# A change to a kernel

A Trainium2 kernel in Tile for eight cores. Each change is traced through the code before it is run; then its result is given, and at the end why.

## The inputs

From the reference program:

~~~python
kernel_name = 'mk_vit_tower_postln_d1_tok_img512_r4_fbab72'
~~~

The reference program's inputs, by name, type and shape, before any split over the cores:

~~~text
x: bfloat16 [64, 84, 84, 3]
L0_tok_conv_w: bfloat16 [16, 16, 15, 128]
L0_tok_conv_b: bfloat16 [128]
L0_tok_gamma: bfloat16 [128]
L0_tok_beta: bfloat16 [128]
L0_tok_dense_w: bfloat16 [128, 128]
L0_tok_dense_b: bfloat16 [128]
L0_attn_K1_w: bfloat16 [128, 128]
L0_attn_K1_b: bfloat16 [128]
L0_attn_Q1_w: bfloat16 [128, 128]
L0_attn_K2_w: bfloat16 [128, 128]
L0_attn_K2_b: bfloat16 [128]
L0_attn_Q2_w: bfloat16 [128, 128]
L0_attn_V_w: bfloat16 [128, 128]
L0_attn_lambda_q1: bfloat16 [8, 1]
L0_attn_lambda_k1: bfloat16 [8, 1]
L0_attn_lambda_q2: bfloat16 [8, 1]
L0_attn_lambda_k2: bfloat16 [8, 1]
L0_attn_gn_w: bfloat16 [128]
L0_attn_gn_b: bfloat16 [128]
L0_attn_out_w: bfloat16 [128, 128]
L0_attn_out_b: bfloat16 [128]
L0_ffn_gfc1_w: bfloat16 [128, 128]
L0_ffn_gfc1_b: bfloat16 [128]
L0_ffn_gfc2_w: bfloat16 [8, 128]
L0_ffn_gfc2_b: bfloat16 [8]
L0_ffn_W1: bfloat16 [512, 128]
L0_ffn_b1: bfloat16 [512]
L0_ffn_W2: bfloat16 [128, 512]
L0_ffn_b2: bfloat16 [128]
L0_ffn_ln_g: bfloat16 [128]
L0_ffn_ln_b: bfloat16 [128]
L0_ffn_tv_W1: bfloat16 [8, 512, 128]
L0_ffn_tv_b1: bfloat16 [8, 512]
L0_ffn_tv_W2: bfloat16 [8, 128, 512]
L0_ffn_tv_b2: bfloat16 [8, 128]
L0_ffn_tv_ln_g: bfloat16 [8, 128]
L0_ffn_tv_ln_b: bfloat16 [8, 128]
~~~

## The kernel

This version passes the check below.

~~~python
import contextlib
import concourse.bass as bass
from concourse import mybir
from concourse.libnrt import PhysicalAddress
from concourse.replica_groups import logical_to_physical_core_id
from concourse.kernels.custom_comms.operand import get_peer_info
BF = mybir.dt.bfloat16
F32 = mybir.dt.float32
ACT = mybir.ActivationFunctionType
ALU = mybir.AluOpType
AX = mybir.AxisListType
def input_shard_spec():
    c8 = ("core_a", "core_b", "hbm")
    return {"x": (c8, None, None, None), "L0_ffn_tv_W1": (c8, None, None), "L0_ffn_tv_W2": (c8, None, None)}
def _t(h):
    return h[tuple(slice(None) for _ in h.shape)]
def _d(h, offset, dims):
    return bass.AP(_t(h).tensor, offset, [list(d) for d in dims])
def kernel(tc, ins, outs):
    nc = tc.nc
    I = lambda n: ins[n]
    out = outs[0]
    with tc.sbuf_pool(name="sb", bufs=1) as sb, tc.psum_pool(name="ps", bufs=1) as ps:
        ncnt = [0]
        def S(shape, dt, name):
            return sb.tile(shape, dt, name=name)
        def PB(bank, shape, dt, name):
            ncnt[0] += 1
            return ps.tile(shape, dt, name=f"{name}_{ncnt[0]}", offset=2048 * bank)
        def after(*ins):
            es = contextlib.ExitStack()
            for i in ins:
                es.enter_context(tc.issue_after(i.ins))
            return es
        nc.scalar.preload_act_table_set("natural_log_exp_and_others")
        xt = S([40, 5 + 18 * 252], BF, "xt")
        onesq = S([128, 512], BF, "onesq")
        nc.vector.memset(onesq[:], 1.0)
        nc.vector.memset(xt[0:8, 0:257], 0.0)
        wc = S([128, 2, 5, 384], BF, "wc")
        nc.sync.dma_start(out=xt[8:40, 2:4541], in_=_d(I("x"), 15 * 252 - 3, [[4032, 4], [21168, 8], [1, 4539]]))
        nc.sync.dma_start(out=xt[0:8, 257:4541], in_=_d(I("x"), 0, [[21168, 8], [1, 4284]]))
        wb = S([96, 5, 384], BF, "wb")
        for h in range(2):
            nc.sync.dma_start(
                out=wc[:, h, :, :],
                in_=_d(I("L0_tok_conv_w"), h * 128 * 1920, [[1920, 128], [1, 1920]]),
            )
        nc.sync.dma_start(out=wb[:], in_=_d(I("L0_tok_conv_w"), 5 * 16 * 1920, [[1920, 96], [1, 1920]]))
        xq = S([40, 2, 18, 54], BF, "xq")
        xqc = S([40, 3 * 972 + 64], BF, "xqc")
        nc.vector.memset(xqc[:, 2916:2980], 0.0)
        wrm = PB(7, [128, 512], F32, "wrm")
        for i in range(8):
            nc.tensor.matmul(wrm[:], onesq[:, 0:128], onesq[:], start=True, stop=True)
        ident = S([128, 128], BF, "ident")
        nc.gpsimd.memset(ident[:], 1.0)
        nc.gpsimd.affine_select(out=ident[:], in_=ident[:], compare_op=ALU.is_equal, fill=0.0, base=0,
                                pattern=[[-1, 128]], channel_multiplier=1)
        PBASE = 56
        pm = S([128, 336], BF, "pm")
        nc.vector.memset(pm[:], 0.0)
        nc.vector.tensor_copy(
            pm[:, PBASE:PBASE + 144].rearrange("p (a b) -> p a b", a=8)[:, :, 0:16],
            ident[:].rearrange("p (a b) -> p a b", a=8),
        )
        zt = S([128, 8, 32], BF, "zt")
        qt = [S([128, 8, 32], BF, f"qt{g}") for g in range(2)]
        vbd = S([128, 8, 2, 4, 16], BF, "vbd")
        at = [S([128, 2, 2, 4, 32], BF, f"at{T}") for T in range(2)]
        nc.vector.memset(zt[:], 0.0)
        for g in range(2):
            nc.vector.memset(qt[g][:], 0.0)
        nc.vector.memset(vbd[:], 0.0)
        for T in range(2):
            nc.vector.memset(at[T][:], 0.0)
        vec = S([8, 128], BF, "vec")
        for i, n in enumerate(["L0_tok_dense_b", "L0_attn_out_b", "L0_tok_conv_b", "L0_tok_gamma", "L0_tok_beta",
                               "L0_attn_gn_w", "L0_attn_gn_b", "L0_ffn_gfc1_b"]):
            nc.gpsimd.dma_start(out=vec[i:i + 1, :], in_=_d(I(n), 0, [[128, 1], [1, 128]]))
        wn = S([128, 8, 128], BF, "wn")
        wnames = ["L0_attn_Q1_w", "L0_attn_Q2_w", "L0_attn_K1_w", "L0_attn_K2_w", "L0_attn_V_w", "L0_attn_out_w", "L0_ffn_gfc1_w"]
        dw = S([128, 128], BF, "dw")
        nc.sync.dma_start(out=dw[:], in_=_t(I("L0_tok_dense_w")))
        for i, n in enumerate(wnames):
            nc.sync.dma_start(out=wn[:, i, :], in_=_t(I(n)))
        nc.sync.dma_start(out=wn[0:8, 7, :], in_=_t(I("L0_ffn_gfc2_w")))
        w1n = S([128, 2, 4, 128], BF, "w1n")
        w2n = S([128, 2, 512], BF, "w2n")
        nc.sync.dma_start(out=w1n[:, 0, :, :], in_=_d(I("L0_ffn_tv_W1"), 0, [[512, 128], [1, 512]]))
        nc.sync.dma_start(out=w2n[:, 0, :], in_=_d(I("L0_ffn_tv_W2"), 0, [[512, 128], [1, 512]]))
        nc.sync.dma_start(out=w1n[:, 1, :, :], in_=_d(I("L0_ffn_W1"), 0, [[512, 128], [1, 512]]))
        nc.sync.dma_start(out=w2n[:, 1, :], in_=_t(I("L0_ffn_W2")))
        cen = S([128, 128], BF, "cen")
        nc.gpsimd.tensor_scalar_add(cen[:], ident[:], -1.0 / 128.0)
        kbrow = S([1, 8, 2, 16], BF, "kbrow")
        for m, n in enumerate(["L0_attn_K1_b", "L0_attn_K2_b"]):
            nc.gpsimd.dma_start(out=kbrow[:, :, m, :], in_=_d(I(n), 0, [[128, 1], [16, 8], [1, 16]]))
        lamr = S([1, 4, 8], BF, "lamr")
        for i, n in enumerate(["L0_attn_lambda_q1", "L0_attn_lambda_q2", "L0_attn_lambda_k1", "L0_attn_lambda_k2"]):
            nc.gpsimd.dma_start(out=lamr[:, i, :], in_=_d(I(n), 0, [[8, 1], [1, 8]]))
        tvb1 = S([8, 512], BF, "tvb1")
        tvb2 = S([9, 128], BF, "tvb2")
        b1r = S([1, 512], BF, "b1r")
        gb2c = S([8, 1], BF, "gb2c")
        gb2r = S([1, 8], BF, "gb2r")
        lnt = S([9, 2, 128], BF, "lnt")
        nc.gpsimd.dma_start(out=gb2r[:], in_=_d(I("L0_ffn_gfc2_b"), 0, [[8, 1], [1, 8]]))
        nc.gpsimd.dma_start(out=gb2c[:], in_=_d(I("L0_ffn_gfc2_b"), 0, [[1, 8], [1, 1]]))
        nc.sync.dma_start(out=tvb1[:], in_=_t(I("L0_ffn_tv_b1")))
        nc.sync.dma_start(out=b1r[:], in_=_d(I("L0_ffn_b1"), 0, [[512, 1], [1, 512]]))
        nc.sync.dma_start(out=tvb2[0:8, :], in_=_t(I("L0_ffn_tv_b2")))
        nc.sync.dma_start(out=tvb2[8:9, :], in_=_d(I("L0_ffn_b2"), 0, [[128, 1], [1, 128]]))
        for i, (a, b) in enumerate([("L0_ffn_tv_ln_g", "L0_ffn_ln_g"), ("L0_ffn_tv_ln_b", "L0_ffn_ln_b")]):
            nc.sync.dma_start(out=lnt[0:8, i, :], in_=_t(I(a)))
            nc.sync.dma_start(out=lnt[8:9, i, :], in_=_d(I(b), 0, [[128, 1], [1, 128]]))
        mrow = S([1, 2, 8, 2, 8], BF, "mrow")
        nc.gpsimd.memset(mrow[:], 0.0)
        mv_ = mrow[:].rearrange("p m a b c -> p m (a b c)").rearrange("p m (a t d) -> p m a t d", a=4, t=2)
        for m in range(2):
            nc.gpsimd.memset(mv_[:, m, :, m, :], 1.0)
        kbd = [S([128, 2, 200], BF, f"kbd{g}") for g in range(2)]
        hones = S([128, 64], BF, "hones")
        nc.gpsimd.memset(hones[:], 0.0)
        for a in range(4):
            nc.gpsimd.memset(hones[32 * a:32 * a + 32, 16 * a:16 * a + 16], 1.0)
        gmat = S([128, 128], F32, "gmat")
        nc.gpsimd.memset(gmat[:], 0.0)
        for g in range(4):
            nc.gpsimd.memset(gmat[32 * g:32 * g + 32, 32 * g:32 * g + 32], 1.0 / 800.0)
        epst = S([128, 2], F32, "epst")
        nc.vector.memset(epst[:, 0:1], 1e-3)
        nc.vector.memset(epst[:, 1:2], 1e-5)
        gx = S([9, 25, 8], BF, "gx")
        nc.gpsimd.memset(gx[:], 1.0)
        coef = S([9, 128], F32, "coef")
        nc.gpsimd.memset(coef[:], 0.03)
        nc.gpsimd.affine_select(out=coef[:], in_=coef[:], compare_op=ALU.is_ge, fill=1.0 - 8 * 0.03, base=7,
                                pattern=[[0, 128]], channel_multiplier=-1)
        lnf = S([9, 2, 128], F32, "lnf")
        nc.gpsimd.tensor_copy(lnf[:], lnt[:])
        onef = S([1, 128], F32, "onef")
        nc.gpsimd.memset(onef[:], 1.0)
        xb = xt[:].ap[0][0]
        for j in range(2):
            nc.vector.tensor_copy(xq[:, j], bass.AP(xt[:].tensor, 2 + 48 * j, [[xb, 40], [252, 18], [1, 54]]))
            if j == 0:
                nc.vector.memset(xq[:, 0, :, 0:3], 0.0)
        for j in (3, 4, 2):
            d_ = xqc[:, (j - 2) * 972:(j - 1) * 972].rearrange("p (c r x) -> p c r x", c=3, r=18)
            s_ = bass.AP(xt[:].tensor, 2 + 48 * j, [[xb, 40], [1, 3], [252, 18], [3, 18]])
            if j == 2:
                nc.vector.tensor_copy(d_, s_)
            else:
                nc.scalar.activation(d_, s_, ACT.Copy)
        R0, GR = [-1, 10, 6], [7, 7, 4]
        xka = S([128, 5, 200], BF, "xka")
        xkb = S([128, 4, 200], BF, "xkb")
        xp = PB(0, [128, 2, 1024], BF, "xp")
        def xtr(j, t):
            g, c = divmod(t, 3)
            r, n = R0[g] + 1, GR[g]
            m = 18 * n
            if j < 2:
                src = bass.AP(xq[:].tensor, j * 972 + r * 54 + c, [[xq[:].ap[0][0], 40], [3, m]])
            else:
                m = 128
                k = (j - 2) * 972 + c * 324 + r * 18
                src = xqc[:, k:k + 128]
            bk, tt = (0, t) if t < 5 else (1, t - 5)
            nc.tensor.transpose(xp[0:m, bk, tt * 200 + j * 40:tt * 200 + j * 40 + 40], src, ident[0:40, 0:40])
        SH = [(0, 0), (0, -1), (0, 1), (-1, 0), (1, 0)]
        fp = [PB(4 + g, [128, 384], F32, "fp") for g in range(3)]
        we = [S([128, 384], BF, f"we{g}") for g in range(3)]
        M = [128, 128, 72]
        P0 = [0, 8, 5]
        WS = [wc[:, 0], wc[:, 1], wb[:]]
        for j in (0, 1, 3, 2, 4):
            for t in range(9):
                xtr(j, t)
        nc.vector.tensor_copy(xka[0:126, 0:5, :], xp[0:126, 0, 0:1000].rearrange("p (t c) -> p t c", t=5))
        nc.scalar.activation(xkb[0:126, 0:1, :], xp[0:126, 1, 0:200].rearrange("p (t c) -> p t c", t=1), ACT.Copy)
        nc.scalar.activation(xkb[0:72, 1:4, :], xp[0:72, 1, 200:800].rearrange("p (t c) -> p t c", t=3), ACT.Copy)
        for g in range(3):
            k = 96 if g == 2 else 128
            for i, (a, b) in enumerate(SH):
                off = PBASE + (R0[g] - P0[g] - a) * 18 - 1 - b
                nc.tensor.matmul(fp[g][0:M[g], :], pm[0:k, off:off + M[g]], WS[g][:, i, :], start=(i == 0), stop=(i == 4))
            if g == 1:
                nc.vector.tensor_copy(we[g][0:M[g]], fp[g][0:M[g]])
            else:
                nc.scalar.activation(we[g][0:M[g]], fp[g][0:M[g]], ACT.Copy)
        cp = PB(3, [128, 512], F32, "cp")
        nc.tensor.matmul(cp[:, 272:280], vec[:], ident[0:8, 0:8], start=True, stop=True)
        cf = S([128, 8], F32, "cf")
        nc.vector.tensor_copy(cf[:], cp[:, 272:280])
        yp = PB(7, [128, 200], F32, "yp")
        for t in range(9):
            g, c = divmod(t, 3)
            K = 18 * GR[g]
            xk = xka[0:K, t, :] if t < 5 else xkb[0:K, t - 5, :]
            nc.tensor.matmul(yp[:], we[g][0:K, c * 128:c * 128 + 128], xk, start=(t == 0), stop=(t == 8))
        yb = S([128, 8, 25], BF, "yb")
        ypv = yp[:].rearrange("p (j i b) -> p b i j", j=5, i=5)
        ybv = yb[:].rearrange("p b (i j) -> p b i j", i=5)
        nc.vector.tensor_scalar_add(ybv, ypv, cf[:, 2:3])
        yc = PB(4, [128, 200], F32, "yc")
        nc.tensor.matmul(yc[:], cen[:], yb[:].rearrange("p b s -> p (b s)"), start=True, stop=True)
        sq = S([128, 200], BF, "sq")
        nc.scalar.activation(sq[:], yc[:], ACT.Square)
        wp = PB(2, [128, 8, 128], BF, "wp")
        for i in range(4):
            nc.tensor.transpose(wp[:, i, :], wn[:, i, :], ident[:])
        dwp = PB(0, [128, 128], BF, "dwp")
        nc.tensor.transpose(dwp[:], dw[:], ident[:])
        wqk = S([128, 2, 8, 2, 16], BF, "wqk")
        for u in range(2):
            nc.vector.tensor_copy(wqk[:, u].rearrange("p h m d -> p m h d"), wp[:, 2 * u:2 * u + 2, :].rearrange("p m (h d) -> p m h d", h=8))
        dwT = S([128, 128], BF, "dwT")
        nc.scalar.activation(dwT[:], dwp[:], ACT.Copy)
        colb = S([128, 8], BF, "colb")
        nc.scalar.activation(colb[:], cp[:, 272:280], ACT.Copy)
        wcp = PB(1, [128, 512], F32, "wcp")
        pe_w = nc.tensor.matmul(wcp[:], dwT[:], wqk[:].rearrange("p u h m d -> p (u h m d)"), start=True, stop=True)
        wcq = S([128, 2, 2, 128], BF, "wcq")
        nc.vector.tensor_scalar_mul(wcq[:, 0].rearrange("p g d -> p (g d)"), wcp[:, 0:256], cf[:, 3:4])
        nc.vector.tensor_scalar_mul(wcq[:, 1].rearrange("p g d -> p (g d)"), wcp[:, 256:512], cf[:, 3:4])
        with after(pe_w):
            vp = PB(5, [128, 200], F32, "vp")
            nc.tensor.matmul(vp[:], onesq[:, 0:128], sq[:], start=True, stop=True)
        rs1 = S([128, 200], F32, "rs1")
        nc.scalar.activation(rs1[:], vp[:], ACT.Ln, bias=epst[:, 0:1], scale=1.0 / 128.0)
        ac_x = nc.scalar.activation(rs1[:], rs1[:], ACT.Exp, scale=-0.5)
        yn = S([128, 200], BF, "yn")
        nc.vector.tensor_mul(yn[:], yc[:], rs1[:])
        wd = S([128, 128], BF, "wd")
        nc.gpsimd.tensor_scalar_mul(wd[:], dw[:], cf[:, 3:4])
        nc.tensor.matmul(cp[:, 290:291], dw[:], colb[:, 4:5], start=True, stop=True)
        zb = S([128, 1], F32, "zb")
        nc.vector.tensor_add(zb[:], cp[:, 290:291], cf[:, 0:1])
        zbb = S([128, 1], BF, "zbb")
        nc.vector.tensor_copy(zbb[:], zb[:])
        w_ = wqk[:].rearrange("p u h m d -> p (u h m d)")
        for g in range(2):
            nc.tensor.matmul(cp[:, 284 + g:285 + g], w_[:, g * 128:g * 128 + 128], zbb[:], start=True, stop=True)
            nc.tensor.matmul(cp[:, 286 + g:287 + g], w_[:, 256 + g * 128:384 + g * 128], zbb[:], start=True, stop=False)
            nc.tensor.matmul(cp[:, 286 + g:287 + g], kbrow[:].rearrange("p h m d -> p (h m d)")[:, g * 128:g * 128 + 128], onesq[0:1, 0:1], start=False, stop=True)
        for m in range(2):
            nc.tensor.matmul(cp[:, 288 + m:289 + m], mrow[:, m].rearrange("p a b c -> p (a b c)"), onesq[0:1, 0:1], start=True, stop=True)
        qkc = S([128, 6], F32, "qkc")
        nc.vector.tensor_copy(qkc[:], cp[:, 284:290])
        kbm = S([128, 2], F32, "kbm")
        nc.vector.tensor_scalar_mul(kbm[:], qkc[:, 4:6], qkc[:, 3:4])
        qk = [PB(6 + g, [128, 2, 200], F32, f"qk{g}") for g in range(2)]
        for g in range(2):
            for u in range(2):
                pe_k = nc.tensor.matmul(qk[g][:, u, :], wcq[:, u, g, :], yn[:], start=True, stop=True)
        dv_k = nc.vector.tensor_scalar_add(qt[0][:, :, 0:25], qk[0][:, 0, :].rearrange("p (b s) -> p b s", b=8), qkc[:, 0:1])
        nc.scalar.activation(qt[1][:, :, 0:25], qk[1][:, 0, :].rearrange("p (b s) -> p b s", b=8), ACT.Identity, bias=qkc[:, 1:2])
        for m in range(2):
            dv_k = nc.vector.tensor_scalar(kbd[0][:, m, :], qk[0][:, 1, :], qkc[:, 2:3], qkc[:, 4 + m:5 + m], op0=ALU.add, op1=ALU.mult)
            ac_q = nc.scalar.activation(kbd[1][:, m, :], qk[1][:, 1, :], ACT.Identity, bias=kbm[:, m:m + 1], scale=qkc[:, 4 + m:5 + m])
        with after(pe_k, ac_q, dv_k):
            zp = PB(0, [128, 200], F32, "zp")
            nc.tensor.matmul(zp[:], wd[:], yn[:], start=True, stop=True)
            nc.vector.tensor_scalar_add(zt[:, :, 0:25], zp[:].rearrange("p (b s) -> p b s", b=8), zb[:, 0:1])
            nc.tensor.transpose(wp[:, 4, :], wn[:, 4, :], ident[:])
            wp2 = PB(0, [128, 3, 128], BF, "wp2")
            for i in range(5, 7):
                nc.tensor.transpose(wp2[:, i - 5, :], wn[:, i, :], ident[:])
            nc.tensor.transpose(wp2[:, 2, 0:8], wn[0:8, 7, :], ident[0:8, 0:8])
            wrest = S([128, 392], BF, "wrest")
            ac_v = nc.scalar.activation(wrest[:, 0:128], wp[:, 4, :], ACT.Copy)
            wv, wo, wg1, wg2 = wrest[:, 0:128], wrest[:, 128:256], wrest[:, 256:384], wrest[:, 384:392]
        sp = PB(4, [128, 4, 512], F32, "sp")
        for T in range(2):
            for i4 in range(4):
                b = T * 4 + i4
                for hg in range(2):
                    for a in range(4):
                        o_ = sp[32 * i4:32 * i4 + 32, a, T * 100 + hg * 50:T * 100 + hg * 50 + 50]
                        pe_s = nc.tensor.matmul(o_, qt[hg][32 * a:32 * a + 32, b, :],
                                         kbd[hg][32 * a:32 * a + 32, :, b * 25:b * 25 + 25],
                                         start=True, stop=True, tile_position=(32 * a, 32 * i4))
        with after(pe_s):
            vps = PB(2, [128, 8, 2, 16], F32, "vps")
            for b in range(8):
                for a in range(4):
                    nc.tensor.matmul(vps[32 * a:32 * a + 32, b], zt[:, b, :],
                                     wv.rearrange("p (g a d) -> p a g d", g=2, a=4)[:, a], start=True, stop=True)
            for a in range(4):
                e = slice(32 * a, 32 * a + 32)
                nc.scalar.activation(vbd[e, :, :, a, :], vps[e], ACT.Copy)
        def smax(T):
            sv = sp[:, :, T * 100:T * 100 + 100].rearrange("p a (g k) -> p a g k", k=25)
            mx = S([128, 4, 4, 1], F32, f"mx{T}")
            nc.vector.tensor_reduce(out=mx[:, :, :, 0], in_=sv, op=ALU.max, axis=AX.X)
            e0 = S([128, 4, 4, 25], F32, f"e0{T}")
            nc.vector.tensor_sub(e0[:], sv, mx[:].to_broadcast([128, 4, 4, 25]))
            return nc.scalar.activation(at[T][:, :, :, :, 0:25].rearrange("p g m a k -> p a (g m) k"), e0[:], ACT.Exp, scale=0.25)
        smax(0)
        ac_e1 = smax(1)
        wown = S([128, 8, 128], BF, "wown")
        wbase = S([128, 8, 128], BF, "wbase")
        wall = S([128, 8, 8, 128], BF, "wall")
        def fw_transpose(u, w, bank):
            tw = PB(bank, [128, 4, 128], F32 if w else BF, "tw")
            for ft in range(4):
                if w == 0:
                    nc.tensor.transpose(tw[:, ft, :], w1n[:, u, ft, :], ident[:])
                else:
                    nc.tensor.matmul(tw[:, ft, :], w2n[:, u, :].rearrange("p (f t) -> p t f", t=4)[:, ft, :], cen[:], start=True, stop=True)
            return tw
        nc.vector.tensor_copy(wown[:, 0:4], fw_transpose(0, 0, 0)[:])
        with after(ac_v):
            nc.scalar.activation(wown[:, 4:8], fw_transpose(0, 1, 1)[:], ACT.Copy)
        with tc.collective(replica_groups=[list(range(8))], shared_outs=[wall[:]], sems=1) as cc:
            (recv,) = cc.sems
            inc = cc.remote_dma_broadcast_einops(wall[:].rearrange("p e w d -> p e (w d)"), wown[:].rearrange("p w d -> p (w d)"),
                                                 remote_sem=recv, repeat="R p f -> S p R f")
            cc.wait_inc(recv, inc, acquire=[wall[:]])
        lmul = S([1, 2, 8], F32, "lmul")
        nc.gpsimd.tensor_mul(lmul[:], lamr[:, 0:2, :], lamr[:, 2:4, :])
        lexp = S([1, 2, 8], F32, "lexp")
        with after(ac_q):
            nc.scalar.activation(lexp[:], lmul[:], ACT.Exp)
        lneg = S([1, 8, 1], F32, "lneg")
        nc.gpsimd.tensor_sub(lneg[:, :, 0], lexp[:, 1, :], lexp[:, 0, :])
        nc.gpsimd.tensor_scalar_add(lneg[:], lneg[:], -0.2)
        l16 = S([1, 8, 16], F32, "l16")
        nc.gpsimd.tensor_copy(l16[:], lneg[:].to_broadcast([1, 8, 16]))
        gb2f = S([8, 1], F32, "gb2f")
        nc.gpsimd.tensor_copy(gb2f[:], gb2c[:])
        tvm = S([9, 2], F32, "tvm")
        tvb2c = S([9, 128], BF, "tvb2c")
        with after(dv_k):
            nc.vector.tensor_reduce(out=tvm[:, 0:1], in_=tvb2[:], op=ALU.add, axis=AX.X)
        nc.gpsimd.tensor_scalar_mul(tvm[:, 1:2], tvm[:, 0:1], 1.0 / 128.0)
        nc.gpsimd.tensor_scalar_sub(tvb2c[:], tvb2[:], tvm[:, 1:2])
        with after(pe_s):
            nc.tensor.matmul(cp[:, 0:128], dwT[:], cen[:], start=True, stop=True)
            nc.tensor.matmul(cp[:, 128:256], wn[:, 5, :], cen[:], start=True, stop=True)
            for ft in range(4):
                nc.tensor.matmul(cp[:, 300 + ft:301 + ft], b1r[:].rearrange("p (f t) -> p t f", t=4)[:, ft, :], onesq[0:1, 0:1], start=True, stop=True)
            nc.tensor.matmul(cp[:, 305:313], onesq[0:1, 0:128], gb2r[:], start=True, stop=True)
            nc.scalar.activation(wrest[:, 128:392], wp2[:].rearrange("p i d -> p (i d)")[:, 0:264], ACT.Copy)
            nc.tensor.matmul(cp[:, 316:317], wo, colb[:, 6:7], start=True, stop=True)
            c1 = S([128, 1], F32, "c1")
            nc.vector.tensor_add(c1[:], cp[:, 316:317], cf[:, 1:2])
            c2 = S([128, 1], BF, "c2")
            nc.vector.tensor_add(c2[:], c1[:], zb[:])
            nc.tensor.matmul(cp[:, 304:305], cen[:], c2[:], start=True, stop=True)
            nc.tensor.matmul(cp[:, 313:314], l16[:].rearrange("p a b -> p (a b)"), onef[:, 0:1], start=True, stop=True)
            lc = S([128, 14], F32, "lc")
            nc.vector.tensor_copy(lc[:], cp[:, 300:314])
        o = S([128, 8, 25], F32, "o")
        st = S([128, 2, 8], F32, "st")
        acs = []
        def attn(T, *prev):
            i_ = slice(4 * T, 4 * T + 4)
            tp = PB(T, [128, 4, 128], BF, f"tp{T}")
            with after(*prev):
                for q in range(4):
                    nc.tensor.transpose(tp[:, q, :], at[T][:].rearrange("p g m a k -> p (g m) (a k)")[:, q, :], ident[:])
            att = S([128, 2, 2, 128], BF, f"att{T}")
            nc.vector.tensor_copy(att[:].rearrange("p g m q -> p (g m q)"), tp[:].rearrange("p m q -> p (m q)"))
            atv = att[:].rearrange("p g m (i q) -> p g m i q", i=4)
            op = PB(2 + T, [128, 2, 2, 4, 32], F32, f"op{T}")
            for hg in range(2):
                h = slice(64 * hg, 64 * hg + 64)
                nc.tensor.matmul(op[h, 1, :, :, 0:25], hones[:], atv[:, hg, :, :, 0:25], start=True, stop=True)
            for hg in range(2):
                h = slice(64 * hg, 64 * hg + 64)
                for i4 in range(4):
                    pe_o = nc.tensor.matmul(op[h, 0, :, i4, 0:25], vbd[:, T * 4 + i4, hg].rearrange("p a d -> p (a d)"),
                                     atv[:, hg, :, i4, 0:25], start=True, stop=True)
            rS = S([128, 2, 4, 25], F32, f"rS{T}")
            nc.scalar.activation(rS[:], op[:, 1, :, :, 0:25], ACT.Ln)
            acs.append(nc.scalar.activation(rS[:], rS[:], ACT.Exp, scale=-1.0))
            ow = S([128, 2, 4, 25], F32, f"ow{T}")
            nc.vector.tensor_mul(ow[:], op[:, 0, :, :, 0:25], rS[:])
            nc.vector.scalar_tensor_tensor(o[:, i_], ow[:, 1], lc[:, 13:14], ow[:, 0], op0=ALU.mult, op1=ALU.add)
            osq = S([128, 4, 25], F32, f"osq{T}")
            nc.scalar.activation(osq[:], o[:, i_], ACT.Square)
            nc.vector.tensor_reduce(out=st[:, 0, i_], in_=o[:, i_], op=ALU.add, axis=AX.X)
            nc.vector.tensor_reduce(out=st[:, 1, i_], in_=osq[:], op=ALU.add, axis=AX.X)
            return pe_o
        attn(0)
        pe_o = attn(1)
        with after(acs[0]):
            wdC = S([128, 128], BF, "wdC")
            nc.scalar.activation(wdC[:], cp[:, 0:128], ACT.Copy, scale=cf[:, 3:4])
            wosC = S([128, 128], BF, "wosC")
            nc.scalar.activation(wosC[:], cp[:, 128:256], ACT.Copy, scale=cf[:, 5:6])
        with after(acs[1], pe_o):
            nc.scalar.activation(wbase[:, 0:4], fw_transpose(1, 0, 1)[:], ACT.Copy)
        with after(pe_o):
            lp = PB(7, [128, 256], F32, "lp")
            nc.tensor.matmul(lp[:], coef[:], lnf[:].rearrange("p a b -> p (a b)"), start=True, stop=True)
            lng = S([128, 2, 128], F32, "lng")
            nc.scalar.activation(lng[:].rearrange("p a b -> p (a b)"), lp[:], ACT.Copy)
        gp = PB(4, [128, 16, 1], F32, "gp")
        pe_gp = nc.tensor.matmul(gp[:, :, 0], gmat[:], st[:].rearrange("p a b -> p (a b)"), start=True, stop=True)
        gv = S([128, 8], F32, "gv")
        nc.scalar.activation(gv[:], gp[:, 0:8, 0], ACT.Square)
        nc.vector.tensor_sub(gv[:], gp[:, 8:16, 0], gv[:])
        grs = S([128, 8, 1], F32, "grs")
        nc.scalar.activation(grs[:, :, 0], gv[:], ACT.Ln, bias=epst[:, 1:2])
        ac_g = nc.scalar.activation(grs[:], grs[:], ACT.Exp, scale=-0.5)
        oc = S([128, 8, 25], F32, "oc")
        nc.vector.tensor_sub(oc[:], o[:], gp[:, 0:8, :].to_broadcast([128, 8, 25]))
        on = S([128, 25, 8], BF, "on")
        nc.vector.tensor_mul(on[:].rearrange("p s b -> p b s"), oc[:], grs[:].to_broadcast([128, 8, 25]))
        hx = S([128, 25, 8], BF, "hx")
        hxf = hx[:].rearrange("p s b -> p (s b)")
        rp = PB(6, [128, 200], F32, "rp")
        nc.tensor.matmul(rp[:], wdC[:], yn[:].rearrange("p (b s) -> p s b", b=8), start=True, stop=False)
        pe_rp = nc.tensor.matmul(rp[:], wosC[:], on[:].rearrange("p s b -> p (s b)"), start=False, stop=True)
        s2 = S([128, 200], BF, "s2")
        nc.scalar.activation(s2[:], rp[:], ACT.Square, bias=lc[:, 4:5])
        v2 = PB(5, [128, 200], F32, "v2")
        pe_v2 = nc.tensor.matmul(v2[:], onesq[:, 0:128], s2[:], start=True, stop=True)
        r2 = S([128, 200], F32, "r2")
        nc.scalar.activation(r2[:], v2[:], ACT.Ln, bias=epst[:, 1:2], scale=1.0 / 128.0)
        nc.scalar.activation(r2[:], r2[:], ACT.Exp, scale=-0.5)
        nc.vector.scalar_tensor_tensor(hxf, rp[:], lc[:, 4:5], r2[:], op0=ALU.add, op1=ALU.mult)
        G = S([128, 8, 8], BF, "G")
        xg = S([128, 8, 25, 8], BF, "xg")
        def gscale(dst, src, e0=0, e1=8):
            n = e1 - e0
            s_ = bass.AP(src.tensor, src.offset, [[src.ap[0][0], 128], [0, n], [8, 25], [1, 8]])
            g_ = bass.AP(G[:].tensor, 8 * e0, [[G[:].ap[0][0], 128], [8, n], [0, 25], [1, 8]])
            return nc.vector.tensor_mul(dst[:, e0:e1], s_, g_)
        gh = PB(7, [128, 200], F32, "gh")
        pe_gh = nc.tensor.matmul(gh[:], wg1, hxf, start=True, stop=True)
        ghr = S([128, 25, 8], F32, "ghr")
        ac_gh = nc.scalar.activation(ghr[:].rearrange("p s b -> p (s b)"), gh[:], ACT.Relu, bias=cf[:, 7:8])
        ghs = S([128, 8], F32, "ghs")
        nc.vector.tensor_reduce(out=ghs[:], in_=ghr[:].rearrange("p s b -> p b s"), op=ALU.add, axis=AX.X)
        pr = S([128, 8, 8], BF, "pr")
        wg2b = bass.AP(wrest[:].tensor, 384, [[wrest[:].ap[0][0], 128], [1, 8], [0, 8]])
        ghsb = bass.AP(ghs[:].tensor, 0, [[ghs[:].ap[0][0], 128], [0, 8], [1, 8]])
        nc.vector.tensor_mul(pr[:], wg2b, ghsb)
        ghb = S([128, 8], BF, "ghb")
        nc.gpsimd.tensor_copy(ghb[:], ghs[:])
        gq = PB(4, [128, 128], F32, "gq")
        pe_gq = nc.tensor.matmul(gq[:, 0:64], onesq[:, 0:128], pr[:].rearrange("p e b -> p (e b)"), start=True, stop=True)
        nc.tensor.matmul(gq[0:8, 64:72], wg2, ghb[:], start=True, stop=True)
        gb = bass.AP(lc[:].tensor, 5, [[lc[:].ap[0][0], 128], [1, 8], [0, 8]])
        nc.vector.scalar_tensor_tensor(G[:], gq[:, 0:64].rearrange("p (e b) -> p e b", e=8), 1.0 / 25.0, gb, op0=ALU.mult, op1=ALU.add)
        for e0, e1 in [(0, 2), (2, 4), (4, 8)]:
            dv_x = gscale(xg[:], hx[:], e0, e1)
        gqb = bass.AP(gq[:].tensor, gq[:].offset + 64, [[gq[:].ap[0][0], 8], [0, 25], [1, 8]])
        nc.scalar.activation(gx[0:8], gqb, ACT.Identity, bias=gb2f[:, 0:1], scale=1.0 / 25.0)
        with after(pe_gh, ac_gh):
            nc.scalar.activation(wbase[:, 4:8], fw_transpose(1, 1, 1)[:], ACT.Copy)
        gxf = gx[:].rearrange("p s b -> p (s b)")
        H = [(0, 128), (128, 200)]
        hl = [S([128, 128], F32, f"hl{u}") for u in range(2)]
        mine = [S([128, 128], BF, "mine0"), S([72, 128], BF, "mine1")]
        hr = S([128, 4, 200], BF, "hr")
        hg_ = [S([128, 8, 25, 8], BF, f"hg{ft}") for ft in range(4)]
        FB = [0, 5, 4, 1]
        def warm(n):
            w = PB(2, [128, 128], F32, "w")
            for _ in range(n):
                nc.tensor.matmul(w[:], onesq[:, 0:128], onesq[:, 0:128], start=True, stop=True)
        with after(pe_gp, ac_g):
            warm(2)
        with after(pe_rp):
            warm(4)
        with after(pe_v2):
            warm(10)
        with after(pe_gh):
            warm(4)
        with after(pe_gq, dv_x):
            hqp = PB(6, [128, 2, 128], F32, "hqp")
            for u in range(2):
                n = H[u][1] - H[u][0]
                nc.tensor.matmul(hqp[0:n, u, :], hxf[:, slice(*H[u])], ident[:], start=True, stop=True)
                nc.vector.tensor_add(hl[u][0:n], hqp[0:n, u, :], lng[0:n, 1, :])
            warm(3)
        def f1(ft):
            fps = PB(FB[ft], [128, 200], F32, f"f1{ft}")
            with after(pe_gq):
                nc.tensor.matmul(fps[:], wbase[:, ft, :], hxf, start=True, stop=False)
            for e in range(8):
                nc.tensor.matmul(fps[:], wall[:, e, ft, :], xg[:, e].rearrange("p s b -> p (s b)"), start=False, stop=False)
            nc.tensor.matmul(fps[:], tvb1[:].rearrange("p (f t) -> p t f", t=4)[:, ft, :], gxf[0:8], start=False, stop=True)
            nc.scalar.activation(hr[:, ft, :], fps[:], ACT.Relu, bias=lc[:, ft:ft + 1])
            src = hr[:, ft, :]
            gscale(hg_[ft][:], src)
        fo = [PB(2 + u, [H[u][1] - H[u][0], 128], F32, f"fo{u}") for u in range(2)]
        def f2(u, ft):
            h = slice(*H[u])
            if ft == 0:
                with after(pe_gq):
                    nc.tensor.matmul(fo[u][:], hxf[:, h], cen[:], start=True, stop=False)
                nc.tensor.matmul(fo[u][:], gxf[:, h], tvb2c[:], start=False, stop=False)
            nc.tensor.matmul(fo[u][:], hr[:, ft, h], wbase[:, 4 + ft, :], start=False, stop=False)
            for e in range(8):
                nc.tensor.matmul(fo[u][:], hg_[ft][:, e].rearrange("p s b -> p (s b)")[:, h], wall[:, e, 4 + ft, :],
                                 start=False, stop=(ft == 3 and e == 7))
        for ft in range(4):
            f1(ft)
        for u in range(2):
            for ft in range(4):
                f2(u, ft)
        def rstd(varap, name):
            r = S([varap.shape[0], 1], F32, name)
            nc.scalar.activation(r[:], varap, ACT.Ln, bias=epst[0:varap.shape[0], 1:2])
            nc.scalar.activation(r[:], r[:], ACT.Exp, scale=-0.5)
            return r
        def stats(src, n, name):
            s6 = S([n, 6], F32, name + "s")
            nc.vector.bn_stats(s6[:], src)
            mv = S([n, 2], F32, name + "m")
            nc.vector.bn_aggr(mv[:], s6[:])
            return mv
        def ln34(u):
            n = H[u][1] - H[u][0]
            s3 = S([n, 128], F32, f"s3{u}")
            r = S([n, 1], F32, f"r3{u}")
            nc.scalar.activation(s3[:], fo[u][:], ACT.Square, accum_out=r[:])
            nc.scalar.activation(r[:], r[:], ACT.Ln, bias=epst[0:n, 1:2], scale=1.0 / 128.0)
            nc.scalar.activation(r[:], r[:], ACT.Exp, scale=-0.5)
            t1 = S([n, 128], F32, f"t1{u}")
            nc.vector.tensor_mul(t1[:], fo[u][:], lng[0:n, 0, :])
            t2 = S([n, 128], F32, f"t2{u}")
            nc.vector.scalar_tensor_tensor(t2[:], t1[:], r[:, 0:1], hl[u][0:n], op0=ALU.mult, op1=ALU.add)
            mv = stats(t2[:], n, f"l4{u}")
            r = rstd(mv[:, 1:2], f"r4{u}")
            nc.vector.tensor_scalar(mine[u][:], t2[:], mv[:, 0:1], r[:, 0:1], op0=ALU.subtract, op1=ALU.mult)
        for u in range(2):
            ln34(u)
        land = tc.dram_tile([1600, 128], BF, name="land")
        ld = land[:]
        zz = S([128, 1600], BF, "zz")
        nc.gpsimd.memset(zz[:], 0.0)
        nc.sync.dma_start(out=bass.AP(ld.tensor, ld.offset, [[1600, 128], [1, 1600]]), in_=zz[:])
        SP_ = [(0, 16), (16, 9)]
        half = [bass.AP(ld.tensor, ld.offset + s0 * 128, [[3200, 64], [1, n * 128]]) for s0, n in SP_]
        with tc.collective(replica_groups=[list(range(8))], shared_outs=[ld], sems=2) as cc:
            for arm in tc.SwitchCoreId([mybir.EngineType.Pool], n=256):
                rank = arm.logical % 8
                base = arm.logical - rank
                addr = [PhysicalAddress.from_phys(logical_to_physical_core_id(base + r, arm.node_id_4), arm.node_id_4) for r in range(8)]
                to = get_peer_info(arm.pa, addr[0])
                for u, (s0, n) in enumerate(SP_):
                    dst = bass.AP(ld.tensor, ld.offset + rank * 25600 + s0 * 128, [[128, n], [3200, 8], [1, 128]])
                    cc.remote_dma(dst, mine[u][:], remote_sem=cc.sems[u], pid=to.peer_pid,
                                  routing_id=to.peer_routing_id, dma_engine_mask=to.peer_dma_mask)
                if rank == 0:
                    inc = sum(get_peer_info(p, addr[0]).peer_dma_mask.bit_count() for p in addr)
                    for u in range(2):
                        cc.wait_inc(cc.sems[u], inc, acquire=[half[u]])
        for u, (s0, n) in enumerate(SP_):
            (nc.sync if u == 0 else nc.scalar).dma_start(out=_d(out, s0 * 128, [[3200, 64], [1, n * 128]]), in_=half[u])
~~~

## The check

Each version is built for the chip and then run in the instruction-level simulator with its race detector on. The run must end, and the outputs must be finite and agree with the reference within bounds. A version can fail by a data race, a semaphore race, a deadlock, NaN or inf, wrong values, a read of memory that it has not written, or a refusal by the build. The simulator fills memory that was never written with NaN and refuses most reads of bytes that still belong to an earlier tile. Tile gives a tile its slot at its first write; tiles of one tag take their slots in the order in which the code first writes them, while other ready work may be reordered; a deadlock over slots is found when the kernel is built.

## Change 1, to the kernel above

~~~diff
--- before.py
+++ after.py
@@ -124,10 +124,10 @@
         nc.gpsimd.memset(hones[:], 0.0)
         for a in range(4):
             nc.gpsimd.memset(hones[32 * a:32 * a + 32, 16 * a:16 * a + 16], 1.0)
-        gmat = S([128, 128], F32, "gmat")
+        gmat = S([128, 128], BF, "gmat")
         nc.gpsimd.memset(gmat[:], 0.0)
         for g in range(4):
-            nc.gpsimd.memset(gmat[32 * g:32 * g + 32, 32 * g:32 * g + 32], 1.0 / 800.0)
+            nc.gpsimd.memset(gmat[32 * g:32 * g + 32, 32 * g:32 * g + 32], 1.0)
         epst = S([128, 2], F32, "epst")
         nc.vector.memset(epst[:, 0:1], 1e-3)
         nc.vector.memset(epst[:, 1:2], 1e-5)
@@ -251,24 +251,34 @@
         nc.vector.tensor_copy(qkc[:], cp[:, 284:290])
         kbm = S([128, 2], F32, "kbm")
         nc.vector.tensor_scalar_mul(kbm[:], qkc[:, 4:6], qkc[:, 3:4])
+        wown = S([128, 8, 128], BF, "wown")
+        wbase = S([128, 8, 128], BF, "wbase")
+        wall = S([128, 8, 8, 128], BF, "wall")
+        def fw_transpose(u, w, bank):
+            tw = PB(bank, [128, 4, 128], F32 if w else BF, "tw")
+            for ft in range(4):
+                if w == 0:
+                    nc.tensor.transpose(tw[:, ft, :], w1n[:, u, ft, :], ident[:])
+                else:
+                    nc.tensor.matmul(tw[:, ft, :], w2n[:, u, :].rearrange("p (f t) -> p t f", t=4)[:, ft, :], cen[:], start=True, stop=True)
+            return tw
+        nc.vector.tensor_copy(wown[:, 0:4], fw_transpose(0, 0, 0)[:])
         qk = [PB(6 + g, [128, 2, 200], F32, f"qk{g}") for g in range(2)]
         for g in range(2):
             for u in range(2):
                 pe_k = nc.tensor.matmul(qk[g][:, u, :], wcq[:, u, g, :], yn[:], start=True, stop=True)
-        dv_k = nc.vector.tensor_scalar_add(qt[0][:, :, 0:25], qk[0][:, 0, :].rearrange("p (b s) -> p b s", b=8), qkc[:, 0:1])
+        nc.vector.tensor_scalar_add(qt[0][:, :, 0:25], qk[0][:, 0, :].rearrange("p (b s) -> p b s", b=8), qkc[:, 0:1])
+        dv_k = nc.vector.scalar_tensor_tensor(
+            kbd[0][:], bass.AP(qk[0][:].tensor, qk[0][:].offset + 200, [[qk[0][:].ap[0][0], 128], [0, 2], [1, 200]]), qkc[:, 2:3],
+            bass.AP(qkc[:].tensor, 4, [[qkc[:].ap[0][0], 128], [1, 2], [0, 200]]), op0=ALU.add, op1=ALU.mult)
         nc.scalar.activation(qt[1][:, :, 0:25], qk[1][:, 0, :].rearrange("p (b s) -> p b s", b=8), ACT.Identity, bias=qkc[:, 1:2])
         for m in range(2):
-            dv_k = nc.vector.tensor_scalar(kbd[0][:, m, :], qk[0][:, 1, :], qkc[:, 2:3], qkc[:, 4 + m:5 + m], op0=ALU.add, op1=ALU.mult)
             ac_q = nc.scalar.activation(kbd[1][:, m, :], qk[1][:, 1, :], ACT.Identity, bias=kbm[:, m:m + 1], scale=qkc[:, 4 + m:5 + m])
         with after(pe_k, ac_q, dv_k):
             zp = PB(0, [128, 200], F32, "zp")
             nc.tensor.matmul(zp[:], wd[:], yn[:], start=True, stop=True)
             nc.vector.tensor_scalar_add(zt[:, :, 0:25], zp[:].rearrange("p (b s) -> p b s", b=8), zb[:, 0:1])
             nc.tensor.transpose(wp[:, 4, :], wn[:, 4, :], ident[:])
-            wp2 = PB(0, [128, 3, 128], BF, "wp2")
-            for i in range(5, 7):
-                nc.tensor.transpose(wp2[:, i - 5, :], wn[:, i, :], ident[:])
-            nc.tensor.transpose(wp2[:, 2, 0:8], wn[0:8, 7, :], ident[0:8, 0:8])
             wrest = S([128, 392], BF, "wrest")
             ac_v = nc.scalar.activation(wrest[:, 0:128], wp[:, 4, :], ACT.Copy)
             wv, wo, wg1, wg2 = wrest[:, 0:128], wrest[:, 128:256], wrest[:, 256:384], wrest[:, 384:392]
@@ -288,30 +298,33 @@
                 for a in range(4):
                     nc.tensor.matmul(vps[32 * a:32 * a + 32, b], zt[:, b, :],
                                      wv.rearrange("p (g a d) -> p a g d", g=2, a=4)[:, a], start=True, stop=True)
-            for a in range(4):
+            def vb_copy(a):
                 e = slice(32 * a, 32 * a + 32)
                 nc.scalar.activation(vbd[e, :, :, a, :], vps[e], ACT.Copy)
+            for a in range(3):
+                vb_copy(a)
+        with after(pe_s):
+            wp2 = PB(0, [128, 3, 128], BF, "wp2")
+            for i in range(5, 7):
+                nc.tensor.transpose(wp2[:, i - 5, :], wn[:, i, :], ident[:])
+            nc.tensor.transpose(wp2[:, 2, 0:8], wn[0:8, 7, :], ident[0:8, 0:8])
+            nc.scalar.activation(wrest[:, 128:392], wp2[:].rearrange("p i d -> p (i d)")[:, 0:264], ACT.Copy)
+            nc.tensor.matmul(cp[:, 316:317], wo, colb[:, 6:7], start=True, stop=True)
+        c2 = S([128, 1], BF, "c2")
         def smax(T):
             sv = sp[:, :, T * 100:T * 100 + 100].rearrange("p a (g k) -> p a g k", k=25)
             mx = S([128, 4, 4, 1], F32, f"mx{T}")
             nc.vector.tensor_reduce(out=mx[:, :, :, 0], in_=sv, op=ALU.max, axis=AX.X)
             e0 = S([128, 4, 4, 25], F32, f"e0{T}")
+            if T == 1:
+                nc.vector.scalar_tensor_tensor(c2[:], cp[:, 316:317], cf[:, 1:2], zb[:], op0=ALU.add, op1=ALU.add)
+                nc.tensor.matmul(cp[:, 304:305], cen[:], c2[:], start=True, stop=True)
             nc.vector.tensor_sub(e0[:], sv, mx[:].to_broadcast([128, 4, 4, 25]))
             return nc.scalar.activation(at[T][:, :, :, :, 0:25].rearrange("p g m a k -> p a (g m) k"), e0[:], ACT.Exp, scale=0.25)
-        smax(0)
+        ac_e0 = smax(0)
         ac_e1 = smax(1)
-        wown = S([128, 8, 128], BF, "wown")
-        wbase = S([128, 8, 128], BF, "wbase")
-        wall = S([128, 8, 8, 128], BF, "wall")
-        def fw_transpose(u, w, bank):
-            tw = PB(bank, [128, 4, 128], F32 if w else BF, "tw")
-            for ft in range(4):
-                if w == 0:
-                    nc.tensor.transpose(tw[:, ft, :], w1n[:, u, ft, :], ident[:])
-                else:
-                    nc.tensor.matmul(tw[:, ft, :], w2n[:, u, :].rearrange("p (f t) -> p t f", t=4)[:, ft, :], cen[:], start=True, stop=True)
-            return tw
-        nc.vector.tensor_copy(wown[:, 0:4], fw_transpose(0, 0, 0)[:])
+        with after(ac_e0):
+            vb_copy(3)
         with after(ac_v):
             nc.scalar.activation(wown[:, 4:8], fw_transpose(0, 1, 1)[:], ACT.Copy)
         with tc.collective(replica_groups=[list(range(8))], shared_outs=[wall[:]], sems=1) as cc:
@@ -343,32 +356,26 @@
             for ft in range(4):
                 nc.tensor.matmul(cp[:, 300 + ft:301 + ft], b1r[:].rearrange("p (f t) -> p t f", t=4)[:, ft, :], onesq[0:1, 0:1], start=True, stop=True)
             nc.tensor.matmul(cp[:, 305:313], onesq[0:1, 0:128], gb2r[:], start=True, stop=True)
-            nc.scalar.activation(wrest[:, 128:392], wp2[:].rearrange("p i d -> p (i d)")[:, 0:264], ACT.Copy)
-            nc.tensor.matmul(cp[:, 316:317], wo, colb[:, 6:7], start=True, stop=True)
-            c1 = S([128, 1], F32, "c1")
-            nc.vector.tensor_add(c1[:], cp[:, 316:317], cf[:, 1:2])
-            c2 = S([128, 1], BF, "c2")
-            nc.vector.tensor_add(c2[:], c1[:], zb[:])
-            nc.tensor.matmul(cp[:, 304:305], cen[:], c2[:], start=True, stop=True)
             nc.tensor.matmul(cp[:, 313:314], l16[:].rearrange("p a b -> p (a b)"), onef[:, 0:1], start=True, stop=True)
             lc = S([128, 14], F32, "lc")
             nc.vector.tensor_copy(lc[:], cp[:, 300:314])
         o = S([128, 8, 25], F32, "o")
-        st = S([128, 2, 8], F32, "st")
-        acs = []
-        def attn(T, *prev):
+        st = S([128, 2, 8], BF, "st")
+        acs, acq = [], []
+        att = [S([128, 2, 2, 128], BF, f"att{T}") for T in range(2)]
+        for T in range(2):
+            tp = PB(T, [128, 4, 128], BF, f"tp{T}")
+            for q in range(4):
+                pe_t = nc.tensor.transpose(tp[:, q, :], at[T][:].rearrange("p g m a k -> p (g m) (a k)")[:, q, :], ident[:])
+            nc.vector.tensor_copy(att[T][:].rearrange("p g m q -> p (g m q)"), tp[:].rearrange("p m q -> p (m q)"))
+        def attn(T):
             i_ = slice(4 * T, 4 * T + 4)
-            tp = PB(T, [128, 4, 128], BF, f"tp{T}")
-            with after(*prev):
-                for q in range(4):
-                    nc.tensor.transpose(tp[:, q, :], at[T][:].rearrange("p g m a k -> p (g m) (a k)")[:, q, :], ident[:])
-            att = S([128, 2, 2, 128], BF, f"att{T}")
-            nc.vector.tensor_copy(att[:].rearrange("p g m q -> p (g m q)"), tp[:].rearrange("p m q -> p (m q)"))
-            atv = att[:].rearrange("p g m (i q) -> p g m i q", i=4)
-            op = PB(2 + T, [128, 2, 2, 4, 32], F32, f"op{T}")
+            atv = att[T][:].rearrange("p g m (i q) -> p g m i q", i=4)
+            op = PB([2, 5][T], [128, 2, 2, 4, 32], F32, f"op{T}")
             for hg in range(2):
                 h = slice(64 * hg, 64 * hg + 64)
-                nc.tensor.matmul(op[h, 1, :, :, 0:25], hones[:], atv[:, hg, :, :, 0:25], start=True, stop=True)
+                with after(pe_t):
+                    nc.tensor.matmul(op[h, 1, :, :, 0:25], hones[:], atv[:, hg, :, :, 0:25], start=True, stop=True)
             for hg in range(2):
                 h = slice(64 * hg, 64 * hg + 64)
                 for i4 in range(4):
@@ -381,9 +388,11 @@
             nc.vector.tensor_mul(ow[:], op[:, 0, :, :, 0:25], rS[:])
             nc.vector.scalar_tensor_tensor(o[:, i_], ow[:, 1], lc[:, 13:14], ow[:, 0], op0=ALU.mult, op1=ALU.add)
             osq = S([128, 4, 25], F32, f"osq{T}")
-            nc.scalar.activation(osq[:], o[:, i_], ACT.Square)
-            nc.vector.tensor_reduce(out=st[:, 0, i_], in_=o[:, i_], op=ALU.add, axis=AX.X)
-            nc.vector.tensor_reduce(out=st[:, 1, i_], in_=osq[:], op=ALU.add, axis=AX.X)
+            acq.append(nc.scalar.activation(osq[:], o[:, i_], ACT.Square))
+            with nc.allow_low_precision("matmul operand"):
+                nc.vector.tensor_reduce(out=st[:, 0, i_], in_=o[:, i_], op=ALU.add, axis=AX.X)
+            with nc.allow_low_precision("matmul operand"):
+                nc.vector.tensor_reduce(out=st[:, 1, i_], in_=osq[:], op=ALU.add, axis=AX.X)
             return pe_o
         attn(0)
         pe_o = attn(1)
@@ -392,9 +401,9 @@
             nc.scalar.activation(wdC[:], cp[:, 0:128], ACT.Copy, scale=cf[:, 3:4])
             wosC = S([128, 128], BF, "wosC")
             nc.scalar.activation(wosC[:], cp[:, 128:256], ACT.Copy, scale=cf[:, 5:6])
-        with after(acs[1], pe_o):
+        with after(acq[1], pe_o):
             nc.scalar.activation(wbase[:, 0:4], fw_transpose(1, 0, 1)[:], ACT.Copy)
-        with after(pe_o):
+        with after(acq[1], pe_o):
             lp = PB(7, [128, 256], F32, "lp")
             nc.tensor.matmul(lp[:], coef[:], lnf[:].rearrange("p a b -> p (a b)"), start=True, stop=True)
             lng = S([128, 2, 128], F32, "lng")
@@ -402,13 +411,13 @@
         gp = PB(4, [128, 16, 1], F32, "gp")
         pe_gp = nc.tensor.matmul(gp[:, :, 0], gmat[:], st[:].rearrange("p a b -> p (a b)"), start=True, stop=True)
         gv = S([128, 8], F32, "gv")
-        nc.scalar.activation(gv[:], gp[:, 0:8, 0], ACT.Square)
-        nc.vector.tensor_sub(gv[:], gp[:, 8:16, 0], gv[:])
+        nc.scalar.activation(gv[:], gp[:, 0:8, 0], ACT.Square, scale=1.0 / 800.0)
+        nc.vector.scalar_tensor_tensor(gv[:], gp[:, 8:16, 0], 1.0 / 800.0, gv[:], op0=ALU.mult, op1=ALU.subtract)
         grs = S([128, 8, 1], F32, "grs")
         nc.scalar.activation(grs[:, :, 0], gv[:], ACT.Ln, bias=epst[:, 1:2])
         ac_g = nc.scalar.activation(grs[:], grs[:], ACT.Exp, scale=-0.5)
         oc = S([128, 8, 25], F32, "oc")
-        nc.vector.tensor_sub(oc[:], o[:], gp[:, 0:8, :].to_broadcast([128, 8, 25]))
+        nc.vector.scalar_tensor_tensor(oc[:], gp[:, 0:8, :].to_broadcast([128, 8, 25]), -1.0 / 800.0, o[:], op0=ALU.mult, op1=ALU.add)
         on = S([128, 25, 8], BF, "on")
         nc.vector.tensor_mul(on[:].rearrange("p s b -> p b s"), oc[:], grs[:].to_broadcast([128, 8, 25]))
         hx = S([128, 25, 8], BF, "hx")
@@ -465,21 +474,15 @@
             w = PB(2, [128, 128], F32, "w")
             for _ in range(n):
                 nc.tensor.matmul(w[:], onesq[:, 0:128], onesq[:, 0:128], start=True, stop=True)
-        with after(pe_gp, ac_g):
-            warm(2)
-        with after(pe_rp):
-            warm(4)
-        with after(pe_v2):
-            warm(10)
-        with after(pe_gh):
-            warm(4)
+        for p, n in [(pe_o, 4), (pe_gp, 10), (pe_rp, 5), (pe_v2, 13), (pe_gh, 7)]:
+            with after(p):
+                warm(n)
         with after(pe_gq, dv_x):
             hqp = PB(6, [128, 2, 128], F32, "hqp")
             for u in range(2):
                 n = H[u][1] - H[u][0]
                 nc.tensor.matmul(hqp[0:n, u, :], hxf[:, slice(*H[u])], ident[:], start=True, stop=True)
                 nc.vector.tensor_add(hl[u][0:n], hqp[0:n, u, :], lng[0:n, 1, :])
-            warm(3)
         def f1(ft):
             fps = PB(FB[ft], [128, 200], F32, f"f1{ft}")
             with after(pe_gq):
~~~

### Trace

1. Hunks in order.
   - `gmat`: F32 to BF, block value 1/800 to 1.0.
   - `wown`, `wbase`, `wall`, `fw_transpose` move up; `fw_transpose(0, 0, 0)` (bank 0) runs before `qk`.
   - `kbd[0]`: two `tensor_scalar` calls become one `scalar_tensor_tensor` with hand-built access patterns; `dv_k` names it.
   - `wp2` (bank 0), its copy to `wrest[:, 128:392]` and the `cp[:, 316:317]` matmul move behind `pe_s`.
   - `vb_copy(3)` waits for `ac_e0`.
   - `c1` disappears; `c2` and `cp[:, 304:305]` move into `smax(1)`.
   - `st` becomes BF. Both `tp` transposes are hoisted; `op1` moves from bank 3 to bank 5.
   - `acq` is a new list used in `after`.
   - `gv` and `oc` absorb 1/800.
   - The `warm` calls are regrouped on bank 2.

2. Bank 0. `tp`, `wp2` and others share offset 0. First writes in code order are now `xp`, `dwp`, `tw`(0,0,0), `zp`, `wp2`, `tp0`, `f10`. Could one tile need a later one in order to be released?
   - `dwp` is released by the `dwT` copy.
   - `tw` is released by `nc.vector.tensor_copy(wown[:, 0:4], ...)`, which needs only `w1n` and `ident`.
   - `zp` is released by the `zt` add, held behind `dv_k`, which depends on `qk` in bank 6.
   - `wp2` is released by the `wrest[:, 128:392]` copy.
   - `tp0` is released by the `att[0]` copy.

   Every release depends on earlier work only. `tw` is 4*128*2 = 1024 bytes, inside one bank.

3. Bank 1. The order is `xp`, `wcp`, `tw`(0,1,1), `tp1`, `tw`(1,0,1), `tw`(1,1,1), `f13`. `tw`(0,1,1) has an ACT copy behind `ac_v`, which precedes it. `tp1` needs that copy and `at[1]`. No edge runs backwards.

4. The new `kbd[0]` instruction. in0 is `qk[0][:].offset + 200` with `[0, 2], [1, 200]`. `qk[0]` is [128, 2, 200], so element 200 is `[:, 1, 0]`, and both values of m read elements 200..399. in1 is `qkc` from element 4 with `[1, 2], [0, 200]`: element 4 for m=0 and element 5 for m=1, both inside six columns. Result: (qk + qkc[2]) * qkc[4+m], as before. Is it legal? The Trainium skill's PSUM page allows a VectorE instruction at most one tensor input from PSUM; here in0 is PSUM and in1 is SBUF. Dim 0 steps one row in both. All operands start at partition 0. `qkc` is written by the copy of `cp[:, 284:290]` before the read. This closes.

5. Does ACT still read `qk[1]` correctly? `kbd[1]` and `qt[1]` are unchanged; `qk[1]` is bank 7 and `qk[0]` bank 6, so the engines stay on separate banks. `ac_q` still names the m=1 call.

6. `wrest`. `wv` is columns 0:128, written by `ac_v`. `wo`, `wg1` and `wg2` cover 128:392. The copy reads `wp2` flat 0:264: planes 0 and 1 fully (0..255), then plane 2 columns 0..7, exactly what the transpose into `wp2[:, 2, 0:8]` fills. The matmul of `wo` follows in code and depends on the copy. No unwritten byte is read.

7. `vps` in bank 2. Trips a = 0, 1, 2 copy partitions 0:96; `vb_copy(3)` copies 96:128 after `ac_e0`. Does `ac_e0` wait on `vps`? It reads `e0`, formed from `sp` in banks 4..7. There is no cycle. The a=3 part of `vbd` is read by `pe_o`, with a tracked dependency. `op0` in bank 2 waits for all four copies; they need nothing from `op0`.

8. `c2` in `smax(1)`. Inputs: `cp[:, 316:317]` in PSUM, pointer `cf[:, 1:2]`, and `zb` in SBUF. (cp + cf1) + zb matches the old `c1` + `zb`, without an intermediate tile. The closure runs after `c2` is bound and after the 316 matmul was traced. Column 304 is then written by the `cen` matmul. The `lc` read of 300:314 needs 300..303 (four `b1r` matmuls), 304, 305..312 (`gb2r`) and 313 (`l16`): all written before it. Could a new `start=True` in bank 3 break an open accumulation there? The only multi-matmul groups of `cp` are `cp[:, 286+g]`; their consumer `qkc` feeds `kbd`, which feeds `pe_s`. The moved 316 matmul comes after `pe_s`, and 304 depends on 316, so both groups are closed.

9. `smax(1)` interleaving: DVE works between `mx` and `e0` on bank 3, while the PE write to column 304 waits for `c2`. DVE then reads banks 4..7. The same-bank accesses of `cp` by PE and DVE are on one tensor, which Tile serialises.

10. Hoisted transposes. `att` is a list of two tiles; each loop trip writes `tp{T}` and copies 512 columns to `att[T]`. `pe_t` ends as T=1, q=3, so both `op` groups issue after all eight transposes. Does any transpose need `op`? Each needs `at[T]`, the `tp` bank and `ident` only. No loop forms.

11. `op1` in bank 5. It is 2*2*4*32*4 = 2048 bytes, one bank. Earlier tiles there are `fp`, `vp` and `sp`; `sp` is released when both `smax` calls have read it, and `at[1]` already requires that. Later `v2` and `f11` use bank 5; `v2` follows `rp`, which follows `on`, `st` and `ow1`, and so the reads of `op1` (into `rS1` and `ow1`). Bank 3 now holds only `cp` and then `fo1`. `rS` reads `[:, 1, :, :, 0:25]` and `ow` reads `[:, 0, ...]`, both filled for two h halves.

12. Group norm algebra. `gmat` blocks of 1.0 over 32 channels give raw sums S and Q. `gv` first becomes (S/800)², since the scale acts before Square; then Q*(1/800) - gv gives the variance. `oc` = S*(-1/800) + o. All match. 1.0 is exact in BF. Matmul operands are now both BF, with `gp` F32. Each of `gv` and `oc` has one PSUM tensor input.

13. Rounding of `st`. Is BF enough? Each of 32 partial sums is off by at most about 2^-8 relative, and a group sum averages them. The variance would suffer only if the mean dominated the spread; the group covers 32 different projected channels, and `on` is already BF. The scale error is then near or below other BF roundings. The two BF reductions sit under `nc.allow_low_precision`, which addresses the builder's check.

14. `acq[1]` edges. The `wbase[:, 0:4]` copy and the `lng` copy issue after the T=1 Square on ACT, which depends on `o` and `lc` only. `lp` in bank 7 needs `sp` released. `gh` comes later and waits for the `lng` copy. This closes.

15. Warm loops. Five `w` tiles in bank 2, with 4, 10, 5, 13 and 7 matmuls. The first waits for the release of `op0`, read by `rS0` and `ow0`, neither of which needs PE work behind it. `fo0` is first written later in code, after all warms. The dropped `warm(3)` produced nothing that is read. `hqp` in bank 6 waits for readers of `rp`, as intended.

16. No fault was found. The riskiest new access is the hand-built `kbd[0]` read of `qk[0]`, closed by its offset of 200 with `[0, 2], [1, 200]` staying in a 400-element row; next is the BF rounding of `st`, which step 13 bounds only by estimate. The forecast is that the version builds, ends and agrees.

Verdict before the run: it passes the check (chance of passing: 88 in 100).

### Result

The version passed the check.

## Why change 1 passed

A near version read memory that it had not written, or went out of bounds:

~~~text
concourse.bass_interp.WorkerFailure: Worker process crashed during simulation: 1 (exit code 1), 2 (exit code 1), 3 (exit code 1), 4 (exit code 1), 5 (exit code 1), 6 (exit code 1), 7 (exit code 1), 8 (exit code 1)
Worker 1 raised RuntimeError: Attempt to read data for psum tensor cp_6_307 (id: 6) accessed memory that's partially uninitialized
(The other workers' errors are in this exception's `raised`, and on stderr.)
~~~

From that version to this one:

~~~diff
--- before.py
+++ after.py
@@ -357,4 +357,5 @@
                 nc.tensor.matmul(cp[:, 300 + ft:301 + ft], b1r[:].rearrange("p (f t) -> p t f", t=4)[:, ft, :], onesq[0:1, 0:1], start=True, stop=True)
             nc.tensor.matmul(cp[:, 305:313], onesq[0:1, 0:128], gb2r[:], start=True, stop=True)
+            nc.tensor.matmul(cp[:, 313:314], l16[:].rearrange("p a b -> p (a b)"), onef[:, 0:1], start=True, stop=True)
             lc = S([128, 14], F32, "lc")
             nc.vector.tensor_copy(lc[:], cp[:, 300:314])
~~~

The version holds because every column that the wide copy `nc.vector.tensor_copy(lc[:], cp[:, 300:314])` reads still has a writer traced before it. The change took the writers of that range apart: `cp[:, 304:305]` went into `smax(1)`, the old block around `wrest` and `c1` was taken out of its place (`c1` dropped, the rest moved up), and the matmul into `cp[:, 313:314]` stood directly under the lines taken out. The fourteen columns are now filled by four `b1r` matmuls (300 to 303), the `cen` matmul in `smax(1)` (304), `gb2r` (305 to 312) and `l16` (313).

The near version lacks only the line `nc.tensor.matmul(cp[:, 313:314], l16[:].rearrange("p a b -> p (a b)"), onef[:, 0:1], start=True, stop=True)`. Its run stops with "psum tensor cp_6_307 ... accessed memory that's partially uninitialized": thirteen of the fourteen columns were written and column 313 was not. The message names the tensor and not the reader, but the `lc` copy is the only printed read of `cp` that covers 313, and the line that repairs the version writes that column alone. The deciding rule comes from the check, which refuses a read of memory that was never written. Column 313 would also have reached `lc[:, 13:14]`, the factor in `o`.

On a chip. No chip run of this version is shown, and a pass in the simulator leaves that open.

The trace in hindsight. The forecast was right. Step 8 decided it: it lists the writers of 300:314 one by one, "313 (`l16`)" included, which is the very line the near version lacks.

One step says more than the code does, without harm to the verdict. Step 1 says that the copy to `wrest[:, 128:392]` and the `cp[:, 316:317]` matmul "move behind `pe_s`"; before the change both already stood in a `with after(pe_s):` block, and only the `wp2` transposes are new there.

Step 13 rested on an estimate of the rounding in `st`; the pass settles it for these inputs.

To carry over. When a change moves or deletes some of the matmuls that fill a PSUM range read by one wide copy, list the writer of each column of that range, and confirm each still stands before the copy.
